# A change to a kernel

A Trainium2 kernel in raw Bass. Each change is traced through the code before it is run; then its result is given, and at the end why.

## The inputs

From the reference program:

~~~python
kernel_name = 'mk_sandwich_d1_jaxref_r8_49f40a'
~~~

The reference program's inputs, by name, type and shape:

~~~text
L0_attn_x: float32 [8, 512, 128]
L0_attn_w_qkv: float32 [128, 6144]
L0_attn_w_out: float32 [1024, 128]
L0_ffn_router_W: float32 [128, 15]
L0_ffn_router_b: float32 [15]
L0_ffn_sW1: float32 [128, 128]
L0_ffn_sb1: float32 [128]
L0_ffn_sW2: float32 [128, 128]
L0_ffn_sb2: float32 [128]
L0_ffn_eW1: float32 [15, 128, 128]
L0_ffn_eb1: float32 [15, 128]
L0_ffn_eW2: float32 [15, 128, 128]
L0_ffn_eb2: float32 [15, 128]
~~~

## The kernel

This version passes the check below. Parts that the changes do not touch are left out, as marked.

~~~python
import concourse.bass as bass
from concourse import mybir
from contextlib import ExitStack
P = 128
B, S, D = 8, 512, 128
H = 8
NT = S // P
E = 15
EA = E + 1
TOPK = 3
SCALE = float(D) ** -0.5
EPS = 1e-5
MASKED = -1e30
BIG = 3e38
F32 = mybir.dt.float32
F32R = mybir.dt.float32r
FFN_HEAD = 4
LOOP_HEAD = 6
P_GROUPS = [3], [2], [1, 0]
ROWS = [3, 2, 1, 0]
QKVS = dict(qu=0, ku=1, vu=2, q=3, k=4, v=5)
def castle_moe(nc, x, w_qkv, w_out, router_w, router_b, s_w1, s_b1, s_w2, s_b2, e_w1, e_b1, e_w2, e_b2, out):
    ALU, ACT, AX = mybir.AluOpType, mybir.ActivationFunctionType, mybir.AxisListType
    ctx = ExitStack()
    with ctx:
        def sb(name, shape, dt=F32):
            return ctx.enter_context(nc.sbuf_tensor(name, shape, dt))
        def sem(name):
            return ctx.enter_context(nc.semaphore(name))
        vu = sb("vu", [P, NT, H * D])
# ... lines 31 to 41 left out
        SILU_ROW = (NT - 1) * P
        SILU_SIZE = (NT - 1) * S + P
# ... lines 44 to 53 left out
        hidden = [late[:, n * 512:(n + 1) * 512] for n in range(2)]
        ffn, result, normed, x1 = (late[:, n * 512:(n + 1) * 512].rearrange("p (t n) -> p t n", t=NT) for n in range(2, 6))
# ... lines 56 to 60 left out
        w2 = sb("w2", [P, EA, D])
        b1_raw, b1 = sb("b1_raw", [EA, D]), sb("b1", [P, EA])
        b2 = sb("b2", [EA, D])
        rw, rb = sb("rw", [P, E]), sb("rb", [P, E])
        ident, quarter = sb("ident", [P, P]), sb("quarter", [P, NT, P])
# ... lines 66 to 78 left out
        logits, gates = sb("logits", [P, NT, E]), sb("gates", [P, NT, E])
        above, ties, rank = sb("above", [P, NT, E]), sb("ties", [P, NT, E]), sb("rank", [P, NT, E])
        tied, top8, n_above = sb("tied", [P, NT, E, E]), sb("top8", [P, NT, 8]), sb("n_above", [P, NT])
        cw, cw_t = sb("cw", [P, NT, EA]), sb("cw_t", [EA, S])
        bank = [ctx.enter_context(nc.psum_tensor(f"bank{n}", [P, 512], F32)) for n in range(8)]
        b_att, b_q, b_u, b_la = bank[0], bank[1], bank[2], bank[3]
        b_rows, b_pt = bank[4:6], bank[6:8]
        VALUES_V = [1, 3, 8, 9, 10, 11, 12, 13]
        VALUES_A = [0, 2, 4, 5, 6, 7, 14, 15]
        VALUE_BANK = [5, 4, 7, 5, 4, 7, 5, 4, 7, 0, 1, 4, 5, 7, 6, 0]
        def value_bank(k):
            return bank[VALUE_BANK[k]]
        names = """w_loaded x_loaded ffn_loaded res_loaded consts_made stored
            wt_made wt_moved_a wt_moved_v prod_made prod_hi prod_lo wu_hi_made w1_hi_made w1_lo_made splits_made silu_zeroed b1_made b1_moved
            xn_ready xt_made xt_moved xhi_made xlo_made x1_ready val_made val_hi val_moved_a val_moved_v
            q_made u_made qhi_made qlo_made u_moved quku_made tanh_la la_made su_made tanh_made silu_made silu_masked
            row_made row_maxed row_exped inv_made row_normed pt_made pt_hi pt_moved att_made att_moved atok_made
            stats_made mv_made var_ready rstd_ready x1n_ready normed_made yt_made yt_moved yhi_made ylo_made
            logits_made logits_shifted gates_exped route_step ties_ready ties_masked cw_ready cwt_made cwt_moved bias_made ffn_init
            hid_made hid_ready ye_made ye_added result_ready""".split()
        s = {n: sem(n) for n in names}
        for n in QKVS:
            s["w_" + n] = sem("w_" + n)
        def p_blocks(dst, src, rows):
            at = 0
            for i in rows:
                n = min(i + 1, NT - 1)
                yield (dst[:, i * P:i * P + 9 * P].rearrange("p (j q) -> p j q", j=3)[:, 0:n, 0:P] if i <= 1 else
                       dst[:, P:10 * P].rearrange("p (j q) -> p j q", j=3)[:, 0:n, (i - 1) * P:i * P],
                       src[:, at:at + n * P].rearrange("p (j q) -> p j q", q=P))
                at += (i + 1) * P
        def p_bank(h, n):
            return (b_pt[0], b_pt[1], b_u if h == H - 1 else b_q)[n]
        def normalise(dst, tiles, which=range(NT)):
            for t in which:
                last = nc.vector.tensor_scalar(dst[:, t, :], tiles[t], mv[:, t, 0:1], rstd[:, t:t + 1], ALU.subtract, ALU.mult)
            return last
# ... lines 116 to 122 left out
        order = ["qu", "ku", "q", "k", "v"]
        PRODUCT_BANK = [4, 5, 6, 7, 2, 3]
        products = [("mu", 0, 1), ("mq", 2, 3), ("wv", 4, None)]
        prod_dst = dict(mu=(mu_hi, mu_lo), mq=(mq_hi, mq_lo), wv=(wv_hi, wv_lo))
        @block.sync
        def _(sp):
            sp.dma_start(x_in[:, :, :], xv[0]).then_inc(s["x_loaded"], 16)
            for n in ["vu"] + order:
                sp.dma_start(w_raw[n], w_qkv[:, QKVS[n] * 1024:(QKVS[n] + 1) * 1024]).then_inc(s["w_" + n], 16)
            sp.dma_start(wo_raw[:, :, :], w_out.rearrange("(h p) n -> p h n", p=P)).then_inc(s["w_loaded"], 16)
            sp.dma_start(w1_raw[:, 0:E, :], e_w1.rearrange("e d n -> d e n")).then_inc(s["ffn_loaded"], 16)
            sp.dma_start(w1_raw[:, E, :], s_w1).then_inc(s["ffn_loaded"], 16)
            sp.dma_start(w2[:, 0:E, :], e_w2.rearrange("e d n -> d e n")).then_inc(s["ffn_loaded"], 16)
            sp.dma_start(w2[:, E, :], s_w2).then_inc(s["ffn_loaded"], 16)
            sp.dma_start(b1_raw[0:E, :], e_b1).then_inc(s["ffn_loaded"], 16)
            sp.dma_start(b1_raw[E:EA, :], s_b1.rearrange("(a n) -> a n", a=1)).then_inc(s["ffn_loaded"], 16)
            sp.dma_start(b2[0:E, :], e_b2).then_inc(s["ffn_loaded"], 16)
            sp.dma_start(b2[E:EA, :], s_b2.rearrange("(a n) -> a n", a=1)).then_inc(s["ffn_loaded"], 16)
            sp.dma_start(rw[:, :], router_w).then_inc(s["ffn_loaded"], 16)
            sp.dma_start(rb[:, :], router_b.partition_broadcast(P)).then_inc(s["stored"], 16)
            def load_x(b):
                sp.wait_ge(s["xn_ready"], b)
                sp.dma_start(x_in[:, :, :], xv[b]).then_inc(s["x_loaded"], 16)
            def load_residual(b):
                sp.wait_ge(s["x1_ready"], b)
                sp.dma_start(x_res[:, :, :], xv[b]).then_inc(s["res_loaded"], 16)
            def store(b):
                sp.wait_ge(s["result_ready"], b + 1)
                sp.dma_start(ov[b], result[:, :, :]).then_inc(s["stored"], 16)
            load_x(1)
            sp.dma_start(x_res[:, :, :], xv[0]).then_inc(s["res_loaded"], 16)
            with sp.Fori(0, B - 2) as b:
                load_x(b + 2)
                load_residual(b + 1)
                store(b)
            load_residual(B - 1)
            store(B - 2)
            store(B - 1)
            sp.wait_ge(s["stored"], 16 * (B + 1))
        @block.gpsimd
        def _(pool):
# ... lines 164 to 179 left out
            def inv_sqrt(n):
                pool.wait_ge(s["var_ready"], n)
                g.tensor_tensor(rstd[:, :], var_eps[:, :], half_power[:, :], ALU.pow).then_inc(s["rstd_ready"], 1)
            def whole(dst, hi, lo):
                return g.tensor_tensor(dst, hi.bitcast(F32), lo.bitcast(F32), ALU.add)
            def whole_x(n):
                pool.wait_ge(s["xlo_made"], n)
                whole(xn_t[:, :], xn_hi[:, :], xn_lo[:, :]).then_inc(s["xt_moved"], 1)
            def whole_y(b):
                pool.wait_ge(s["ylo_made"], b + 1)
                whole(y_t[:, :], y_hi[:, :], y_lo[:, :]).then_inc(s["yt_moved"], 1)
            def finish(b):
                pool.wait_ge(s["stored"], 16 * b + 16)
                pool.wait_ge(s["normed_made"], 2 * b + 2)
                g.tensor_tensor(result[:, :, :], normed[:, :, :], x1[:, :, :], ALU.add).then_inc(s["result_ready"], 1)
            def add_attention(b):
                pool.wait_ge(s["res_loaded"], 16 * b + 16)
                pool.wait_ge(s["normed_made"], 2 * b + 1)
                g.tensor_tensor(x1[:, :, :], normed[:, :, :], x_res[:, :, :], ALU.add).then_inc(s["x1_ready"], 1)
            def mask_silu(h):
                pool.reg_add(silu_count, silu_count, 1)
                pool.wait_ge(s["consts_made"], 8)
                pool.wait_ge(s["silu_made"], silu_count)
                g.affine_select(out=diag[h % 2], in_=diag[h % 2], compare_op=ALU.is_ge, fill=MASKED, base=0,
                                pattern=[[0, NT], [-1, P]], channel_multiplier=1).then_inc(s["silu_masked"], 1)
            def head(b, h, masks=True, norm=None):
                for n, i in enumerate(ROWS):
                    pool.reg_add(row_count, row_count, 1)
                    pool.wait_ge(s["consts_made"], 8)
                    pool.wait_ge(s["inv_made"], row_count)
                    g.tensor_scalar(probs[i], probs[i], row_inv[:, i:i + 1], 1.0,
                                    ALU.mult, ALU.mult).then_inc(s["row_normed"], 1)
                if norm is not None:
                    inv_sqrt(norm)
                if masks:
                    mask_silu(h + 1)
            def mask_ties(b):
                pool.wait_ge(s["ties_ready"], b + 1)
                pairs = [P, NT, E, E]
                g.tensor_tensor(tied[:, :, :, :], ties[:, :, :].unsqueeze(2).to_broadcast(pairs),
                                lower[:, :, :].unsqueeze(1).to_broadcast(pairs), ALU.mult).then_inc(s["ties_masked"], 1)
# ... lines 221 to 232 left out
            with pool.Fori(0, B - 1) as b:
# ... lines 234 to 237 left out
                mask_silu(0)
                add_attention(b)
                for h in range(LOOP_HEAD):
                    head(b + 1, h, norm={0: 4 * b + 4, FFN_HEAD: 4 * b + 5}.get(h))
                    if h == 1:
                        whole_y(b)
                    if h == 2:
                        mask_ties(b)
                    if h == FFN_HEAD + 1:
                        finish(b)
            for h in range(LOOP_HEAD, H):
# ... lines 249 to 255 left out
        def _(pe):
            mm = nc.tensor.matmul
            def mm3(dst, a_hi, a_lo, c_hi, c_lo, start=True, stop=True, skip=False):
                mm(dst, a_lo, c_hi, start=start, stop=False, skip_group_check=skip)
                mm(dst, a_hi, c_lo, start=False, stop=False, skip_group_check=skip)
                return mm(dst, a_hi, c_hi, start=False, stop=stop, skip_group_check=skip)
            def tile(t):
                return slice(t * P, (t + 1) * P)
            def transpose_x():
                for t in range(NT):
                    last = nc.tensor.transpose(b_q[:, tile(t)], xn[:, t, :], ident[:, :])
                last.then_inc(s["xt_made"], 1)
# ... lines 268 to 282 left out
            def wait_values(k, b):
                if k in VALUES_V:
                    pe.wait_ge(s["val_moved_v"], len(VALUES_V) * b + VALUES_V.index(k) + 1)
                else:
                    pe.wait_ge(s["val_moved_a"], len(VALUES_A) * b + VALUES_A.index(k) + 1)
            def project_u(h):
                c = slice(h * D, (h + 1) * D)
                mm3(b_u[:, :], mu_hi[:, c], mu_lo[:, c], xn_hi[:, :], xn_lo[:, :]).then_inc(s["u_made"], 1)
            def project_q(h):
                c = slice(h * D, (h + 1) * D)
                mm3(b_q[:, :], mq_hi[:, c], mq_lo[:, c], xn_hi[:, :], xn_lo[:, :]).then_inc(s["q_made"], 1)
            def lookahead_logits(g1, first_of=None):
                pe.wait_ge(s["u_moved"], g1)
                if first_of is not None:
                    pe.wait_ge(s["xt_moved"], first_of + 1)
                if not isinstance(g1, int) or g1 > 1:
                    pe.wait_ge(s["silu_made"], g1 - 1)
                for t in range(NT):
                    last = mm(b_la[:, tile(t)], xn_t[:, tile(t)], qu_t[:, tile(t)], start=True, stop=True)
                last.then_inc(s["quku_made"], 1)
            def lookahead_sum(h, g1):
                pe.wait_ge(s["la_made"], g1)
                for t in range(NT):
                    last = mm(b_la[:, tile(t)], la_t[:, t, :], vu[:, t, h * D:(h + 1) * D], start=True, stop=True)
                last.then_inc(s["su_made"], 1)
            def score_row(n):
                i = ROWS[n]
                w = (i + 1) * P
                mm3(b_rows[n % 2][:, 0:w], q_hi[:, tile(i)], q_lo[:, tile(i)], xn_hi[:, 0:w], xn_lo[:, 0:w])\
                    .then_inc(s["row_made"], 1)
            def transpose_rows(rows, dst, signal=True):
                at = 0
                for i in rows:
                    for j in range(i + 1):
                        last = nc.tensor.transpose(dst[:, at:at + P], probs[i][:, tile(j)], ident[:, :])
                        at += P
                last.then_inc(s["pt_made"], 1)
# ... lines 320 to 327 left out
            def hidden_layer(e):
                mm3(b_rows[e % 2][:, :], w1_hi[:, e, :], w1_lo[:, e, :], y_hi[:, :], y_lo[:, :]).then_inc(s["hid_made"], 1)
            def output_layer(b, e):
                pe.wait_ge(s["hid_ready"], EA * b + e + 1)
                if e == 1:
                    pe.wait_ge(s["ffn_init"], b + 1)
                if e >= 2:
                    pe.wait_ge(s["ye_added"], EA * b + e - 1)
                for t in range(NT):
                    last = mm(b_pt[e % 2][:, tile(t)], hidden[e % 2][:, tile(t)], w2[:, e, :], start=True, stop=True)
                last.then_inc(s["ye_made"], 1)
            pe.wait_ge(s["consts_made"], 8)
            for k in range(10):
                m, half = k // 2, k % 2
                if half == 0:
                    pe.wait_ge(s["w_" + order[m]], 16)
                if k >= 4:
                    pe.wait_ge(s["wt_moved_a" if k % 2 == 0 else "wt_moved_v"], (k - 4) // 2 + 1)
                for n in range(4):
                    c = (half * 4 + n) * D
# ... lines 348 to 361 left out
                        last = mm(bank[PRODUCT_BANK[k]][:, tile(n)], w_t[:, left, h * D:(h + 1) * D], rhs, start=True, stop=True)
                    last.then_inc(s["prod_made"], 1)
                    k += 1
            def head(b, h, finishing=None):
                g0 = H * b + h
                pe.wait_ge(s["qlo_made"], g0 + 1)
                if h == 0:
                    wait_values(11, b)
                score_row(0)
                if h == 0:
                    wait_values(12, b)
                score_row(1)
                if h < H - 1:
                    lookahead_logits(g0 + 2)
                if h >= 2:
                    pe.wait_ge(s["pt_moved"], 3 * g0 - 1)
                    attend(h - 1, 2)
                    attend(h - 1, 3)
# ... lines 380 to 390 left out
                if h:
                    pe.wait_ge(s["pt_moved"], 3 * g0)
                    attend(h - 1, 0)
                if h == H - 1 and not isinstance(b, int):
# ... lines 395 to 399 left out
                    lookahead_sum(h + 1, g0 + 2)
                    project_q(h + 1)
                if finishing is not None and h == 2:
                    pe.wait_ge(s["logits_shifted"], finishing + 1)
                pe.wait_ge(s["row_normed"], 4 * g0 + 1)
                if h == 0:
                    wait_values(14, b)
# ... lines 407 to 425 left out
            def transpose_x1n(b, dst):
                pe.wait_ge(s["x1n_ready"], b + 1)
                for t in range(NT):
                    last = nc.tensor.transpose(dst[:, tile(t)], x1n[:, t, :], ident[:, :])
                last.then_inc(s["yt_made"], 1)
            def router_logits(b):
                pe.wait_ge(s["yt_moved"], b + 1)
                for t in range(NT):
                    c = slice(t * 16, t * 16 + E)
                    last = mm(b_u[:, c], y_t[:, tile(t)], rw[:, :], start=True, stop=True)
                last.then_inc(s["logits_made"], 1)
            def experts(b):
                pe.wait_ge(s["cw_ready"], b + 1)
                if not isinstance(b, int):
                    pe.wait_ge(s["u_moved"], H * b + H + FFN_HEAD + 2)
                for t in range(NT):
                    last = nc.tensor.transpose(b_u[0:EA, tile(t)], cw[:, t, :], ident[:, :])
                last.then_inc(s["cwt_made"], 1)
                pe.wait_ge(s["w1_lo_made"], 2)
                pe.wait_ge(s["b1_moved"], 1)
                hidden_layer(0)
                hidden_layer(1)
                pe.wait_ge(s["cwt_moved"], b + 1)
                if not isinstance(b, int):
                    pe.wait_ge(s["pt_moved"], 3 * (H * b + H + FFN_HEAD) - 1)
                for t in range(NT):
                    last = mm(b_pt[1][:, tile(t)], cw_t[:, tile(t)], b2[:, :], start=True, stop=True)
                last.then_inc(s["bias_made"], 1)
                for e in range(EA):
                    output_layer(b, e)
                    if e + 2 < EA:
                        hidden_layer(e + 2)
            def attend_last(b):
                pe.wait_ge(s["pt_moved"], 3 * (H * b + H))
                for j in range(NT):
                    last = attend(H - 1, j)
                last.then_inc(s["att_made"], 1)
            def attention_tokens(b):
                pe.wait_ge(s["att_moved"], b + 1)
                for t in range(NT):
                    last = nc.tensor.transpose(b_pt[0][:, tile(t)], att_t[:, tile(t)], ident[:, :])
                last.then_inc(s["atok_made"], 1)
# ... lines 468 to 487 left out
            with pe.Fori(0, B - 1) as b:
# ... lines 489 to 512 left out
                for h in range(FFN_HEAD):
                    head(b + 1, h, finishing=b)
                pe.wait_ge(s["qlo_made"], H * (b + 1) + FFN_HEAD + 1)
                experts(b)
                for h in range(FFN_HEAD, LOOP_HEAD):
                    head(b + 1, h)
            for h in range(LOOP_HEAD, H):
                head(B - 1, h)
            attend_last(B - 1)
# ... lines 522 to 526 left out
        def _(act):
            a = nc.scalar.activation
            def move_x(n):
                act.wait_ge(s["xt_made"], n)
                a(xn_hi[:, :], b_q[:, :], ACT.Copy).then_inc(s["xhi_made"], 1)
            def move_values(k, made):
                act.wait_ge(s["val_made"], made)
                t, half = (k % 8) // 2, k % 2
                c = slice(half * 512, half * 512 + 512)
                if 8 <= k < 14:
                    a(vp_hi[:, t, c], value_bank(k)[:, :], ACT.Copy).then_inc(s["val_hi"], 1)
                else:
                    a(vu[:, t, c] if k < 8 else vp_last[:, c], value_bank(k)[:, :], ACT.Copy).then_inc(s["val_moved_a"], 1)
            def move_u(g1):
                act.wait_ge(s["u_made"], g1)
                a(qu_t[:, :], b_u[:, :], ACT.Copy).then_inc(s["u_moved"], 1)
            def q_high(g1):
                act.wait_ge(s["q_made"], g1)
                a(q_hi[:, :], b_q[:, :], ACT.Copy).then_inc(s["qhi_made"], 1)
            def tanh_logits(g1):
                act.wait_ge(s["quku_made"], g1)
                a(b_la[:, :], b_la[:, :], ACT.Tanh, scale=0.5).then_inc(s["tanh_la"], 1)
            def tanh_sums(g1):
                act.wait_ge(s["su_made"], g1)
                a(tanh_su[:, :, :], b_la[:, :].rearrange("p (t q) -> p t q", t=NT), ACT.Tanh, scale=-1.0)\
                    .then_inc(s["tanh_made"], 1)
# ... lines 553 to 564 left out
            def head(b, h, finishing=None):
                g0 = H * b + h
                for n, i in enumerate(ROWS):
                    act.wait_ge(s["row_maxed"], 4 * g0 + n + 1)
                    a(probs[i], probs[i], ACT.Exp, bias=neg_max[:, i:i + 1], scale=-1.0,
                      accum_out=row_sum[:, i:i + 1]).then_inc(s["row_exped"], 1)
                    if n == 0 and h < H - 1:
                        tanh_logits(g0 + 2)
                    if n == 1 and h == 0:
                        move_values(14, 16 * b + 15)
                if finishing is not None and h == 1:
                    move_x1n(finishing, b_u)
                if h < H - 1:
                    tanh_sums(g0 + 2)
                    q_high(g0 + 2)
                    if h == 0:
                        move_values(15, 16 * b + 16)
                elif not isinstance(b, int):
                    move_x(b + 2)
                if finishing is not None and h == 2:
                    exp_gates(finishing)
                for n, rows in enumerate(P_GROUPS):
                    if n == 2 and h < H - 2:
                        move_u(g0 + 3)
                    act.wait_ge(s["pt_made"], 3 * g0 + n + 1)
                    if 3 in rows:
                        a(p_last[h % 2], b_pt[0][:, 3 * P:4 * P], ACT.Copy)
                    for dst, src in p_blocks(p_hi[h % 2], p_bank(h, n), rows):
                        last = a(dst, src, ACT.Copy)
                    last.then_inc(s["pt_hi"], 1)
            def move_x1n(b, src):
                act.wait_ge(s["yt_made"], b + 1)
                a(y_hi[:, :], src[:, :], ACT.Copy).then_inc(s["yhi_made"], 1)
            def exp_gates(b):
                act.wait_ge(s["logits_shifted"], b + 1)
                a(gates[:, :, :], logits[:, :, :], ACT.Exp).then_inc(s["gates_exped"], 1)
            def relu(b, e):
                act.wait_ge(s["hid_made"], EA * b + e + 1)
                a(hidden[e % 2][:, :], b_rows[e % 2][:, :], ACT.Relu, bias=b1[:, e:e + 1]).then_inc(s["hid_ready"], 1)
            def experts(b):
                act.wait_ge(s["cwt_made"], b + 1)
                a(cw_t[:, :], b_u[0:EA, :], ACT.Copy).then_inc(s["cwt_moved"], 1)
                for e in range(EA):
                    relu(b, e)
            for k in (0, 2, 4, 5, 6, 7):
                move_values(k, k + 1)
            move_u(1)
# ... lines 612 to 652 left out
        def _(dve):
            v = nc.vector
            norm_count, row_count = dve.alloc_register("norm_count"), dve.alloc_register("row_count")
            step_count = dve.alloc_register("step_count")
            dve.reg_mov(norm_count, 0)
            dve.reg_mov(row_count, 0)
            def norm_stats(tiles, which=range(NT)):
                for t in which:
                    last = v.bn_stats(stats[:, t, :], tiles[t])
                if t == NT - 1:
                    last.then_inc(s["stats_made"], 1)
            def norm_aggregate():
                dve.reg_add(norm_count, norm_count, 1)
                dve.wait_ge(s["consts_made"], 8)
                dve.wait_ge(s["stats_made"], norm_count)
                for t in range(NT):
                    last = v.bn_aggr(mv[:, t, :], stats[:, t, :])
                last.then_inc(s["mv_made"], 1)
                dve.wait_ge(s["mv_made"], norm_count)
                v.tensor_scalar(var_eps[:, :], mv[:, :, 1], EPS, None, ALU.add).then_inc(s["var_ready"], 1)
            def low_part(dst, src, hi):
                return v.tensor_tensor(dst, src, hi.bitcast(F32), ALU.subtract)
            def x_low(n):
                dve.wait_ge(s["xhi_made"], n)
                low_part(xn_lo[:, :], b_q[:, :], xn_hi[:, :]).then_inc(s["xlo_made"], 1)
            def move_values(k, made):
                dve.wait_ge(s["val_made"], made)
                v.tensor_copy(vu[:, k // 2, 512:1024], value_bank(k)[:, :]).then_inc(s["val_moved_v"], 1)
            def value_low(k, b):
                dve.wait_ge(s["val_hi"], 6 * b + k - 7)
                t, half = (k % 8) // 2, k % 2
                c = slice(half * 512, half * 512 + 512)
                low_part(vp_lo[:, t, c], value_bank(k)[:, :], vp_hi[:, t, c]).then_inc(s["val_moved_v"], 1)
            def p_low(h, n, made):
                dve.wait_ge(s["pt_hi"], made)
                rows = P_GROUPS[n]
                for (dst, src), (hi, _) in zip(p_blocks(p_lo[h % 2], p_bank(h, n), rows), p_blocks(p_hi[h % 2], p_bank(h, n), rows)):
                    last = low_part(dst, src, hi)
                last.then_inc(s["pt_moved"], 1)
            def q_low(g1):
                dve.wait_ge(s["qhi_made"], g1)
                low_part(q_lo[:, :], b_q[:, :], q_hi[:, :]).then_inc(s["qlo_made"], 1)
            def lookahead(g1):
                dve.wait_ge(s["tanh_la"], g1)
                v.scalar_tensor_tensor(la_t[:, :, :], b_la[:, :].rearrange("p (t q) -> p t q", t=NT), 1.0,
                                       quarter[:, :, :], ALU.add, ALU.mult).then_inc(s["la_made"], 1)
            def silu(g1, h):
                dve.wait_ge(s["silu_zeroed"], 1)
                dve.wait_ge(s["tanh_made"], g1)
                v.scalar_tensor_tensor(diag[h % 2], tanh_su[:, :, :], 1.0, b_la[:, :].rearrange("p (t q) -> p t q", t=NT),
                                       ALU.subtract, ALU.mult).then_inc(s["silu_made"], 1)
# ... lines 704 to 722 left out
            def max_row(n, h):
                i = ROWS[n]
                w = (i + 1) * P
                dve.reg_add(row_count, row_count, 1)
                dve.wait_ge(s["consts_made"], 8)
                dve.wait_ge(s["row_made"], row_count)
                v.tensor_tensor_reduce(out=probs[i], in0=b_rows[n % 2][:, 0:w], in1=neg_silu[h % 2][i],
                                       scale=-1.0, scalar=BIG, op0=ALU.add, op1=ALU.min,
                                       accum_out=neg_max[:, i:i + 1]).then_inc(s["row_maxed"], 1)
            def invert_sum(n, g0):
                i = ROWS[n]
                dve.wait_ge(s["row_exped"], 4 * g0 + n + 1)
                v.reciprocal(row_inv[:, i:i + 1], row_sum[:, i:i + 1]).then_inc(s["inv_made"], 1)
            def head(b, h, finishing=None, finished=None):
                g0 = H * b + h
                dve.wait_ge(s["silu_masked"], g0 + 1)
                max_row(0, h)
                max_row(1, h)
                if h not in (0, FFN_HEAD) or (h and isinstance(b, int)):
                    p_low(h - 1, 2, 3 * g0)
                invert_sum(0, g0)
                stat_tiles, norm, ended = None, None, None
                if finishing is not None and h == 0:
                    dve.wait_ge(s["x1_ready"], finishing + 1)
                    stat_tiles, norm = x1_tiles, (x1n, x1_tiles, 4 * finishing + 4)
                if finishing is not None and h == 1:
                    ended = x1n, x1_tiles, s["x1n_ready"]
                if finished is not None and h == FFN_HEAD:
                    stat_tiles, norm = ffn_tiles, (normed, ffn_tiles, 4 * finished + 5)
                if finished is not None and h == FFN_HEAD + 1:
                    ended = normed, ffn_tiles, s["normed_made"]
                if h == H - 2 and not isinstance(b, int):
                    dve.wait_ge(s["x_loaded"], 16 * b + 32)
                    stat_tiles, norm = x_tiles, (xn, x_tiles, 4 * b + 2)
                if h == H - 1 and not isinstance(b, int):
                    ended = xn, x_tiles, s["xn_ready"]
                if stat_tiles:
                    norm_stats(stat_tiles, (0, 1))
                if ended:
                    normalise(ended[0], ended[1], (2, 3)).then_inc(ended[2], 1)
                if h < H - 1:
                    lookahead(g0 + 2)
                invert_sum(1, g0)
                max_row(2, h)
                max_row(3, h)
                if stat_tiles:
                    norm_stats(stat_tiles, (2, 3))
                if finishing is not None and h == 2:
                    shift_logits(finishing)
                if finishing is not None and h == 3:
                    choose_experts(finishing)
                invert_sum(2, g0)
                invert_sum(3, g0)
                if stat_tiles:
                    norm_aggregate()
                if finishing is not None and h == 1:
                    x1n_low(finishing, b_u)
                if h < H - 1:
                    silu(g0 + 2, h + 1)
                    q_low(g0 + 2)
                elif not isinstance(b, int):
                    x_low(b + 2)
                p_low(h, 0, 3 * g0 + 1)
                p_low(h, 1, 3 * g0 + 2)
                if norm:
                    dve.wait_ge(s["rstd_ready"], norm[2])
                    normalise(norm[0], norm[1], (0, 1))
                if h == H - 1 or (h == FFN_HEAD - 1 and not isinstance(b, int)):
                    p_low(h, 2, 3 * g0 + 3)
                if finishing is not None and h == 2:
                    route_softmax(finishing)
                    compare_gates()
            def x1n_low(b, src):
                dve.wait_ge(s["yhi_made"], b + 1)
                low_part(y_lo[:, :], src[:, :], y_hi[:, :]).then_inc(s["ylo_made"], 1)
            wide, pairs = [P, NT, E], [P, NT, E, E]
            dve.reg_mov(step_count, 0)
            def step(ins):
                ins.then_inc(s["route_step"], 1)
                dve.reg_add(step_count, step_count, 1)
                dve.wait_ge(s["consts_made"], 8)
                dve.wait_ge(s["route_step"], step_count)
            def shift_logits(b):
                dve.wait_ge(s["stored"], 16)
                dve.wait_ge(s["logits_made"], b + 1)
                raw = b_u[:, 0:NT * 16].rearrange("p (t e) -> p t e", t=NT)[:, :, 0:E]
                step(v.tensor_tensor(logits[:, :, :], raw, rb[:, :].unsqueeze(1).to_broadcast(wide), ALU.add))
                step(v.tensor_reduce(top[:, :], logits[:, :, :], AX.X, ALU.max))
                v.tensor_tensor(logits[:, :, :], logits[:, :, :], top[:, :].unsqueeze(2).to_broadcast(wide), ALU.subtract)\
                    .then_inc(s["logits_shifted"], 1)
            def route_softmax(b):
                dve.wait_ge(s["gates_exped"], b + 1)
                step(v.tensor_reduce(route_sum[:, :], gates[:, :, :], AX.X, ALU.add))
                step(v.reciprocal(route_inv[:, :], route_sum[:, :]))
                step(v.tensor_tensor(gates[:, :, :], gates[:, :, :], route_inv[:, :].unsqueeze(2).to_broadcast(wide), ALU.mult))
            def compare_gates():
                for t in range(NT):
                    last = v.max(top8[:, t, :], gates[:, t, :])
                step(last)
                kth = top8[:, :, TOPK - 1:TOPK].to_broadcast(wide)
                v.tensor_tensor(above[:, :, :], gates[:, :, :], kth, ALU.is_gt)
                step(v.tensor_tensor(ties[:, :, :], gates[:, :, :], kth, ALU.is_equal))
                v.tensor_reduce(n_above[:, :], above[:, :, :], AX.X, ALU.add).then_inc(s["ties_ready"], 1)
            def choose_experts(b):
                dve.wait_ge(s["ties_masked"], b + 1)
                step(v.tensor_reduce(rank[:, :, :], tied[:, :, :, :], AX.X, ALU.add))
                step(v.tensor_tensor(rank[:, :, :], rank[:, :, :], n_above[:, :].unsqueeze(2).to_broadcast(wide), ALU.add))
                step(v.scalar_tensor_tensor(ties[:, :, :], rank[:, :, :], float(TOPK), ties[:, :, :], ALU.is_lt, ALU.mult))
                step(v.tensor_tensor(ties[:, :, :], ties[:, :, :], above[:, :, :], ALU.add))
                v.tensor_tensor(cw[:, :, 0:E], ties[:, :, :], gates[:, :, :], ALU.mult).then_inc(s["cw_ready"], 1)
            def experts(b):
                dve.wait_ge(s["bias_made"], b + 1)
                v.tensor_copy(ffn[:, :, :], b_pt[1][:, :].rearrange("p (t n) -> p t n", t=NT)).then_inc(s["ffn_init"], 1)
                dve.wait_ge(s["ffn_init"], b + 1)
                for e in range(EA):
                    dve.wait_ge(s["ye_made"], EA * b + e + 1)
                    if e:
                        dve.wait_ge(s["ye_added"], EA * b + e)
                    for t in range(NT):
                        last = v.scalar_tensor_tensor(ffn[:, t, :], b_pt[e % 2][:, t * P:(t + 1) * P], cw[:, t, e:e + 1],
                                                      ffn[:, t, :], ALU.mult, ALU.add)
                    last.then_inc(s["ye_added"], 1)
                dve.wait_ge(s["ye_added"], EA * b + EA)
            def move_attention(b):
                dve.wait_ge(s["att_made"], b + 1)
                v.tensor_copy(att_t[:, :], b_att[:, :]).then_inc(s["att_moved"], 1)
            def norm_attention(b, n):
                dve.wait_ge(s["rstd_ready"], n)
                normalise(normed, att_tiles).then_inc(s["normed_made"], 1)
# ... lines 852 to 891 left out
            norm_attention(last_b, 4 * last_b + 2)
            dve.wait_ge(s["res_loaded"], 16 * last_b + 16)
            dve.wait_ge(s["normed_made"], 2 * last_b + 1)
            v.tensor_tensor(x1[:, :, :], normed[:, :, :], x_res[:, :, :], ALU.add).then_inc(s["x1_ready"], 1)
            dve.wait_ge(s["x1_ready"], last_b + 1)
            norm_stats(x1_tiles)
            norm_aggregate()
            dve.wait_ge(s["rstd_ready"], 4 * last_b + 3)
            normalise(x1n, x1_tiles).then_inc(s["x1n_ready"], 1)
            x1n_low(last_b, b_u)
            shift_logits(last_b)
            route_softmax(last_b)
            compare_gates()
            choose_experts(last_b)
            experts(last_b)
            norm_stats(ffn_tiles)
            norm_aggregate()
            dve.wait_ge(s["rstd_ready"], 4 * last_b + 4)
            normalise(normed, ffn_tiles).then_inc(s["normed_made"], 1)
            dve.wait_ge(s["stored"], 16 * last_b + 16)
            dve.wait_ge(s["normed_made"], 2 * last_b + 2)
            v.tensor_tensor(result[:, :, :], normed[:, :, :], x1[:, :, :], ALU.add).then_inc(s["result_ready"], 1)
_INS = ["x", "w_qkv", "w_out", "router_W", "router_b", "sW1", "sb1", "sW2", "sb2", "eW1", "eb1", "eW2", "eb2"]
def kernel(**inputs):
# ... lines 916 to 920 left out
    for n in _INS:
        a = np.ascontiguousarray(inputs[("L0_attn_" if n in _INS[:3] else "L0_ffn_") + n])
        arrays[f"in_{n}"] = a
        args.append(nc.dram_tensor(f"in_{n}", a.shape, F32, kind="ExternalInput").ap())
    args.append(nc.dram_tensor("out", (B, S, D), F32, kind="ExternalOutput").ap())
# ... lines 926 to 928 left out
~~~

## The check

Each version is built for the chip and then run in the instruction-level simulator with its race detector on. The run must end, and the outputs must be finite and agree with the reference within bounds. A version can fail by a data race, a semaphore race, a deadlock, NaN or inf, wrong values, a read of memory that it has not written, or a refusal by the build. The simulator fills memory that was never written with NaN and refuses most reads of bytes that still belong to an earlier tile.

## Change 1, to the kernel above

~~~diff
--- before.py
+++ after.py
@@ -86,6 +86,9 @@
         VALUES_V = [1, 3, 8, 9, 10, 11, 12, 13]
         VALUES_A = [0, 2, 4, 5, 6, 7, 14, 15]
         VALUE_BANK = [5, 4, 7, 5, 4, 7, 5, 4, 7, 0, 1, 4, 5, 7, 6, 0]
+        YE_BANK = [bank[6], bank[7], bank[3], bank[1]]
+        CW_BEFORE, BIAS_BEFORE = 3, 5
+        b_cw = bank[2]
         def value_bank(k):
             return bank[VALUE_BANK[k]]
         names = """w_loaded x_loaded ffn_loaded res_loaded consts_made stored
@@ -94,7 +97,7 @@
             q_made u_made qhi_made qlo_made u_moved quku_made tanh_la la_made su_made tanh_made silu_made silu_masked
             row_made row_maxed row_exped inv_made row_normed pt_made pt_hi pt_moved att_made att_moved atok_made
             stats_made mv_made var_ready rstd_ready x1n_ready normed_made yt_made yt_moved yhi_made ylo_made
-            logits_made logits_shifted gates_exped route_step ties_ready ties_masked cw_ready cwt_made cwt_moved bias_made ffn_init
+            logits_made logits_moved logits_shifted gates_exped route_step ties_ready ties_masked cw_ready cwt_made cwt_moved bias_made bias_added
             hid_made hid_ready ye_made ye_added result_ready""".split()
         s = {n: sem(n) for n in names}
         for n in QKVS:
@@ -127,7 +130,7 @@
         @block.sync
         def _(sp):
             sp.dma_start(x_in[:, :, :], xv[0]).then_inc(s["x_loaded"], 16)
-            for n in ["vu"] + order:
+            for n in order[0:2] + ["vu"] + order[2:]:
                 sp.dma_start(w_raw[n], w_qkv[:, QKVS[n] * 1024:(QKVS[n] + 1) * 1024]).then_inc(s["w_" + n], 16)
             sp.dma_start(wo_raw[:, :, :], w_out.rearrange("(h p) n -> p h n", p=P)).then_inc(s["w_loaded"], 16)
             sp.dma_start(w1_raw[:, 0:E, :], e_w1.rearrange("e d n -> d e n")).then_inc(s["ffn_loaded"], 16)
@@ -202,8 +205,10 @@
                 pool.wait_ge(s["silu_made"], silu_count)
                 g.affine_select(out=diag[h % 2], in_=diag[h % 2], compare_op=ALU.is_ge, fill=MASKED, base=0,
                                 pattern=[[0, NT], [-1, P]], channel_multiplier=1).then_inc(s["silu_masked"], 1)
-            def head(b, h, masks=True, norm=None):
+            def head(b, h, masks=True, norm=None, routing=None):
                 for n, i in enumerate(ROWS):
+                    if n == 2 and routing is not None:
+                        mask_ties(routing)
                     pool.reg_add(row_count, row_count, 1)
                     pool.wait_ge(s["consts_made"], 8)
                     pool.wait_ge(s["inv_made"], row_count)
@@ -238,11 +243,9 @@
                 mask_silu(0)
                 add_attention(b)
                 for h in range(LOOP_HEAD):
-                    head(b + 1, h, norm={0: 4 * b + 4, FFN_HEAD: 4 * b + 5}.get(h))
+                    head(b + 1, h, norm={0: 4 * b + 4, FFN_HEAD: 4 * b + 5}.get(h), routing=b if h == 3 else None)
                     if h == 1:
                         whole_y(b)
-                    if h == 2:
-                        mask_ties(b)
                     if h == FFN_HEAD + 1:
                         finish(b)
             for h in range(LOOP_HEAD, H):
@@ -329,12 +332,15 @@
                 mm3(b_rows[e % 2][:, :], w1_hi[:, e, :], w1_lo[:, e, :], y_hi[:, :], y_lo[:, :]).then_inc(s["hid_made"], 1)
             def output_layer(b, e):
                 pe.wait_ge(s["hid_ready"], EA * b + e + 1)
-                if e == 1:
-                    pe.wait_ge(s["ffn_init"], b + 1)
-                if e >= 2:
-                    pe.wait_ge(s["ye_added"], EA * b + e - 1)
-                for t in range(NT):
-                    last = mm(b_pt[e % 2][:, tile(t)], hidden[e % 2][:, tile(t)], w2[:, e, :], start=True, stop=True)
+                if e < 4 and not isinstance(b, int):
+                    if e == 2:
+                        pe.wait_ge(s["silu_made"], H * b + H + FFN_HEAD + 1)
+                    else:
+                        pe.wait_ge(s["pt_moved"], 3 * (H * b + H + FFN_HEAD) - {0: 2, 1: 1, 3: 0}[e])
+                if e >= 4:
+                    pe.wait_ge(s["ye_added"], EA * b + e - 3)
+                for t in range(NT):
+                    last = mm(YE_BANK[e % 4][:, tile(t)], hidden[e % 2][:, tile(t)], w2[:, e, :], start=True, stop=True)
                 last.then_inc(s["ye_made"], 1)
             pe.wait_ge(s["consts_made"], 8)
             for k in range(10):
@@ -400,7 +406,7 @@
                     lookahead_sum(h + 1, g0 + 2)
                     project_q(h + 1)
                 if finishing is not None and h == 2:
-                    pe.wait_ge(s["logits_shifted"], finishing + 1)
+                    pe.wait_ge(s["logits_moved"], finishing + 1)
                 pe.wait_ge(s["row_normed"], 4 * g0 + 1)
                 if h == 0:
                     wait_values(14, b)
@@ -434,24 +440,28 @@
                     c = slice(t * 16, t * 16 + E)
                     last = mm(b_u[:, c], y_t[:, tile(t)], rw[:, :], start=True, stop=True)
                 last.then_inc(s["logits_made"], 1)
-            def experts(b):
+            def transpose_gates(b):
                 pe.wait_ge(s["cw_ready"], b + 1)
                 if not isinstance(b, int):
                     pe.wait_ge(s["u_moved"], H * b + H + FFN_HEAD + 2)
                 for t in range(NT):
-                    last = nc.tensor.transpose(b_u[0:EA, tile(t)], cw[:, t, :], ident[:, :])
+                    last = nc.tensor.transpose(b_cw[0:EA, tile(t)], cw[:, t, :], ident[:, :])
                 last.then_inc(s["cwt_made"], 1)
+            def gated_biases(b):
+                pe.wait_ge(s["cwt_moved"], b + 1)
+                for t in range(NT):
+                    last = mm(b_cw[:, tile(t)], cw_t[:, tile(t)], b2[:, :], start=True, stop=True)
+                last.then_inc(s["bias_made"], 1)
+            def experts(b):
                 pe.wait_ge(s["w1_lo_made"], 2)
                 pe.wait_ge(s["b1_moved"], 1)
                 hidden_layer(0)
                 hidden_layer(1)
-                pe.wait_ge(s["cwt_moved"], b + 1)
-                if not isinstance(b, int):
-                    pe.wait_ge(s["pt_moved"], 3 * (H * b + H + FFN_HEAD) - 1)
-                for t in range(NT):
-                    last = mm(b_pt[1][:, tile(t)], cw_t[:, tile(t)], b2[:, :], start=True, stop=True)
-                last.then_inc(s["bias_made"], 1)
                 for e in range(EA):
+                    if e == CW_BEFORE:
+                        transpose_gates(b)
+                    if e == BIAS_BEFORE:
+                        gated_biases(b)
                     output_layer(b, e)
                     if e + 2 < EA:
                         hidden_layer(e + 2)
@@ -602,9 +612,10 @@
                 act.wait_ge(s["hid_made"], EA * b + e + 1)
                 a(hidden[e % 2][:, :], b_rows[e % 2][:, :], ACT.Relu, bias=b1[:, e:e + 1]).then_inc(s["hid_ready"], 1)
             def experts(b):
-                act.wait_ge(s["cwt_made"], b + 1)
-                a(cw_t[:, :], b_u[0:EA, :], ACT.Copy).then_inc(s["cwt_moved"], 1)
                 for e in range(EA):
+                    if e == CW_BEFORE + 2:
+                        act.wait_ge(s["cwt_made"], b + 1)
+                        a(cw_t[:, :], b_cw[0:EA, :], ACT.Copy).then_inc(s["cwt_moved"], 1)
                     relu(b, e)
             for k in (0, 2, 4, 5, 6, 7):
                 move_values(k, k + 1)
@@ -653,7 +664,9 @@
         def _(dve):
             v = nc.vector
             norm_count, row_count = dve.alloc_register("norm_count"), dve.alloc_register("row_count")
-            step_count = dve.alloc_register("step_count")
+            step_count, logit_count = dve.alloc_register("step_count"), dve.alloc_register("logit_count")
+            dve.reg_mov(step_count, 0)
+            dve.reg_mov(logit_count, 0)
             dve.reg_mov(norm_count, 0)
             dve.reg_mov(row_count, 0)
             def norm_stats(tiles, which=range(NT)):
@@ -735,11 +748,18 @@
                 v.reciprocal(row_inv[:, i:i + 1], row_sum[:, i:i + 1]).then_inc(s["inv_made"], 1)
             def head(b, h, finishing=None, finished=None):
                 g0 = H * b + h
+                routing = h if finishing is not None else None
                 dve.wait_ge(s["silu_masked"], g0 + 1)
                 max_row(0, h)
+                if routing == 3:
+                    largest_gates()
                 max_row(1, h)
+                if routing == 3:
+                    compare_gates()
                 if h not in (0, FFN_HEAD) or (h and isinstance(b, int)):
                     p_low(h - 1, 2, 3 * g0)
+                if routing == 3:
+                    count_above()
                 invert_sum(0, g0)
                 stat_tiles, norm, ended = None, None, None
                 if finishing is not None and h == 0:
@@ -764,14 +784,16 @@
                     lookahead(g0 + 2)
                 invert_sum(1, g0)
                 max_row(2, h)
+                if routing == 2:
+                    add_router_bias(finishing)
                 max_row(3, h)
+                if routing == 2:
+                    max_logit()
                 if stat_tiles:
                     norm_stats(stat_tiles, (2, 3))
-                if finishing is not None and h == 2:
-                    shift_logits(finishing)
-                if finishing is not None and h == 3:
-                    choose_experts(finishing)
                 invert_sum(2, g0)
+                if routing == 2:
+                    shift_logits()
                 invert_sum(3, g0)
                 if stat_tiles:
                     norm_aggregate()
@@ -782,65 +804,106 @@
                     q_low(g0 + 2)
                 elif not isinstance(b, int):
                     x_low(b + 2)
+                if routing == 2:
+                    sum_gates(finishing)
+                if routing == 3:
+                    rank_ties(finishing)
                 p_low(h, 0, 3 * g0 + 1)
+                if routing == 2:
+                    invert_gate_sum()
+                if routing == 3:
+                    rank_all()
                 p_low(h, 1, 3 * g0 + 2)
+                if routing == 2:
+                    scale_gates()
+                if routing == 3:
+                    keep_first_ties()
                 if norm:
                     dve.wait_ge(s["rstd_ready"], norm[2])
                     normalise(norm[0], norm[1], (0, 1))
                 if h == H - 1 or (h == FFN_HEAD - 1 and not isinstance(b, int)):
                     p_low(h, 2, 3 * g0 + 3)
-                if finishing is not None and h == 2:
-                    route_softmax(finishing)
-                    compare_gates()
+                if routing == 3:
+                    choose_experts()
             def x1n_low(b, src):
                 dve.wait_ge(s["yhi_made"], b + 1)
                 low_part(y_lo[:, :], src[:, :], y_hi[:, :]).then_inc(s["ylo_made"], 1)
             wide, pairs = [P, NT, E], [P, NT, E, E]
-            dve.reg_mov(step_count, 0)
             def step(ins):
                 ins.then_inc(s["route_step"], 1)
                 dve.reg_add(step_count, step_count, 1)
+            def wait_step():
                 dve.wait_ge(s["consts_made"], 8)
                 dve.wait_ge(s["route_step"], step_count)
-            def shift_logits(b):
+            def add_router_bias(b):
                 dve.wait_ge(s["stored"], 16)
                 dve.wait_ge(s["logits_made"], b + 1)
                 raw = b_u[:, 0:NT * 16].rearrange("p (t e) -> p t e", t=NT)[:, :, 0:E]
-                step(v.tensor_tensor(logits[:, :, :], raw, rb[:, :].unsqueeze(1).to_broadcast(wide), ALU.add))
+                v.tensor_tensor(logits[:, :, :], raw, rb[:, :].unsqueeze(1).to_broadcast(wide), ALU.add)\
+                    .then_inc(s["logits_moved"], 1)
+                dve.reg_add(logit_count, logit_count, 1)
+            def max_logit():
+                dve.wait_ge(s["consts_made"], 8)
+                dve.wait_ge(s["logits_moved"], logit_count)
                 step(v.tensor_reduce(top[:, :], logits[:, :, :], AX.X, ALU.max))
+            def shift_logits():
+                wait_step()
                 v.tensor_tensor(logits[:, :, :], logits[:, :, :], top[:, :].unsqueeze(2).to_broadcast(wide), ALU.subtract)\
                     .then_inc(s["logits_shifted"], 1)
-            def route_softmax(b):
+            def sum_gates(b):
                 dve.wait_ge(s["gates_exped"], b + 1)
                 step(v.tensor_reduce(route_sum[:, :], gates[:, :, :], AX.X, ALU.add))
+            def invert_gate_sum():
+                wait_step()
                 step(v.reciprocal(route_inv[:, :], route_sum[:, :]))
+            def scale_gates():
+                wait_step()
                 step(v.tensor_tensor(gates[:, :, :], gates[:, :, :], route_inv[:, :].unsqueeze(2).to_broadcast(wide), ALU.mult))
-            def compare_gates():
+            def largest_gates():
+                wait_step()
                 for t in range(NT):
                     last = v.max(top8[:, t, :], gates[:, t, :])
                 step(last)
+            def compare_gates():
                 kth = top8[:, :, TOPK - 1:TOPK].to_broadcast(wide)
+                wait_step()
                 v.tensor_tensor(above[:, :, :], gates[:, :, :], kth, ALU.is_gt)
                 step(v.tensor_tensor(ties[:, :, :], gates[:, :, :], kth, ALU.is_equal))
+            def count_above():
+                wait_step()
                 v.tensor_reduce(n_above[:, :], above[:, :, :], AX.X, ALU.add).then_inc(s["ties_ready"], 1)
-            def choose_experts(b):
+            def rank_ties(b):
                 dve.wait_ge(s["ties_masked"], b + 1)
                 step(v.tensor_reduce(rank[:, :, :], tied[:, :, :, :], AX.X, ALU.add))
+            def rank_all():
+                wait_step()
                 step(v.tensor_tensor(rank[:, :, :], rank[:, :, :], n_above[:, :].unsqueeze(2).to_broadcast(wide), ALU.add))
+            def keep_first_ties():
+                wait_step()
                 step(v.scalar_tensor_tensor(ties[:, :, :], rank[:, :, :], float(TOPK), ties[:, :, :], ALU.is_lt, ALU.mult))
+            def choose_experts():
+                wait_step()
                 step(v.tensor_tensor(ties[:, :, :], ties[:, :, :], above[:, :, :], ALU.add))
+                wait_step()
                 v.tensor_tensor(cw[:, :, 0:E], ties[:, :, :], gates[:, :, :], ALU.mult).then_inc(s["cw_ready"], 1)
             def experts(b):
-                dve.wait_ge(s["bias_made"], b + 1)
-                v.tensor_copy(ffn[:, :, :], b_pt[1][:, :].rearrange("p (t n) -> p t n", t=NT)).then_inc(s["ffn_init"], 1)
-                dve.wait_ge(s["ffn_init"], b + 1)
+                dve.wait_ge(s["cw_ready"], b + 1)
                 for e in range(EA):
+                    if e == BIAS_BEFORE:
+                        dve.wait_ge(s["ye_added"], EA * b + e)
+                        dve.wait_ge(s["bias_made"], b + 1)
+                        v.tensor_tensor(ffn[:, :, :], b_cw[:, :].rearrange("p (t n) -> p t n", t=NT), ffn[:, :, :], ALU.add)\
+                            .then_inc(s["bias_added"], 1)
+                        dve.wait_ge(s["bias_added"], b + 1)
+                    elif e:
+                        dve.wait_ge(s["ye_added"], EA * b + e)
                     dve.wait_ge(s["ye_made"], EA * b + e + 1)
-                    if e:
-                        dve.wait_ge(s["ye_added"], EA * b + e)
                     for t in range(NT):
-                        last = v.scalar_tensor_tensor(ffn[:, t, :], b_pt[e % 2][:, t * P:(t + 1) * P], cw[:, t, e:e + 1],
-                                                      ffn[:, t, :], ALU.mult, ALU.add)
+                        made, weight = YE_BANK[e % 4][:, t * P:(t + 1) * P], cw[:, t, e:e + 1]
+                        if e == 0:
+                            last = v.tensor_scalar(ffn[:, t, :], made, weight, None, ALU.mult)
+                        else:
+                            last = v.scalar_tensor_tensor(ffn[:, t, :], made, weight, ffn[:, t, :], ALU.mult, ALU.add)
                     last.then_inc(s["ye_added"], 1)
                 dve.wait_ge(s["ye_added"], EA * b + EA)
             def move_attention(b):
@@ -899,10 +962,19 @@
             dve.wait_ge(s["rstd_ready"], 4 * last_b + 3)
             normalise(x1n, x1_tiles).then_inc(s["x1n_ready"], 1)
             x1n_low(last_b, b_u)
-            shift_logits(last_b)
-            route_softmax(last_b)
+            add_router_bias(last_b)
+            max_logit()
+            shift_logits()
+            sum_gates(last_b)
+            invert_gate_sum()
+            scale_gates()
+            largest_gates()
             compare_gates()
-            choose_experts(last_b)
+            count_above()
+            rank_ties(last_b)
+            rank_all()
+            keep_first_ties()
+            choose_experts()
             experts(last_b)
             norm_stats(ffn_tiles)
             norm_aggregate()
~~~

### Trace

1. The hunks in order.
   - Names: `YE_BANK` is banks 6, 7, 3, 1, that is `b_pt[0]`, `b_pt[1]`, `b_la`, `b_q`; `b_cw` is bank 2, that is `b_u`. `CW_BEFORE`=3, `BIAS_BEFORE`=5.
   - Semaphores: `ffn_init` goes; `logits_moved` and `bias_added` come.
   - sync: the `vu` weight load moves behind `qu`, `ku`.
   - gpsimd: `mask_ties` moves into head 3, before its third row.
   - PE `output_layer`: four banks, new waits on `silu_made`, `pt_moved`, and `ye_added` at distance 3.
   - PE head 2 waits for `logits_moved`.
   - PE `experts`: the gate transpose goes to e=3, the biases to e=5, both in bank 2.
   - ACT `experts`: the `cw_t` copy moves before `relu(5)`.
   - DVE: the routing is cut into small steps spread over heads 2 and 3; `logit_count` is a new register.
   - DVE `experts`: e=0 writes `ffn`, the bias is added at e=5.
   - DVE tail: the same steps in a straight line.

2. The weight order. Each load has its own semaphore, `s["w_" + n]`, so the reorder does not let increments mix. The waiter of `w_vu` and any aliasing of `w_raw` are in lines left out.

3. `mask_ties` in pool head 3. Could it lock? It waits `ties_ready`, raised by `count_above` after `max_row(1)` and before `invert_sum(0)` on DVE. Pool rows 0 and 1 need `inv_made` from `invert_sum(0)` and `(1)`, which need only `row_exped`. DVE then meets `rank_ties`, waiting `ties_masked`, after `invert_sum(3)`. Pool's masking asks nothing later of DVE. No cycle is seen.

4. Routing in head 2. `add_router_bias` waits `logits_made`, raises `logits_moved`; `max_logit` waits `logit_count`, which was raised by one per batch, so 1, 2, ... 8 match. `shift_logits` calls `wait_step` for `top`. `sum_gates` waits `gates_exped`; ACT's `exp_gates` comes after `q_high(g0 + 2)`, whose `q_made` is issued by `project_q` before PE's `logits_moved` wait. DVE has already passed `silu` and `q_low` by then. The chain closes.

5. Same-engine reads in the split steps. The Trainium skill's Vector engine page says the DRAIN does not make a same-engine read-after-write safe, so each pair needs a wait. `scale_gates` waits for `route_inv`; `largest_gates` for `gates`; `compare_gates` for `top8`; `count_above` for `ties`, the instruction after `above`, on an in-order queue; `rank_all`, `keep_first_ties` and both halves of `choose_experts` each call `wait_step`. `rank_all` reads `n_above`: `ties_masked` follows `ties_ready`. Closed.

6. Starts of the four banks in the loop. Set G = H*b+H+4, the index of head 4 of b+1; for b=0, G=12. Head 3 has index 11 and raises `pt_moved` to 34, 35, 36.
   - e=0 waits 3G-2 = 34: group 0 left bank 6.
   - e=1 waits 35: group 1 left bank 7.
   - e=3 waits 36: group 2 left `b_q`; `p_low(h, 2)` runs inside head 3 for `FFN_HEAD - 1`.
   - e=2 waits `silu_made` 13 = G+1; head 3 calls `silu(g0 + 2, ...)` with 11+2 = 13, the last reader of `b_la`.

   All four entries are ordered.

7. Reuse in the middle. e=4 waits `ye_added` EA*b+1, so e=0 has been read from bank 6. e=9 waits EA*b+6, so e=5 has been read from bank 7. e=15 waits EA*b+12, so e=11 has been read from bank 1. Distance four is right within the loop.

8. Bank 2. `transpose_gates` waits `cw_ready` and `u_moved` G+2 = 14, raised by ACT `move_u(g0 + 3)` in head 3. ACT copies after `cwt_made`; `gated_biases` waits `cwt_moved`. ACT reaches the copy after `relu(4)`; `hidden_layer(4)` is issued after `output_layer(2)`, before anything that needs the copy. DVE reads after `bias_made`, and `output_layer(9)` waits for e=5's `ye_added`, behind that read. No deadlock and no early write.

9. DVE `experts`. e=0 waits `cw_ready` for the weights and `ye_made` EA*b+1; it writes `ffn` whole through `tensor_scalar`, so no old value enters. At e=5 the bias add follows `ye_added` EA*b+5 and precedes the next accumulation through `bias_added`. Each instruction takes one PSUM tensor input, which is legal.

10. The exit of the four banks: what does head 4 of b+1 write next, and has DVE finished reading? The last users are e=12 (bank 6), e=13 (bank 7), e=14 (bank 3), e=15 (bank 1). When PE issues e=15 it knows only `ye_added` EA*b+12. For b=0 that is 12, so reads of e=12 to 15 may be outstanding.

11. Follow PE into `head(b + 1, 4)`. First `pe.wait_ge(s["qlo_made"], g0 + 1)` with g0 = 12: value 13, already waited for before `experts(b)`. `score_row(0)` and `score_row(1)` write banks 4 and 5; their last readers are relus 14 and 15, closed by `hid_ready`. The printed `wait_values` calls are for h==0 only. Then `lookahead_logits(g0 + 2)`, g1 = 14: `pe.wait_ge(s["u_moved"], g1)` wants 14, already met at `transpose_gates`; `first_of` is None; `pe.wait_ge(s["silu_made"], g1 - 1)` wants 13, already met at e=2. It then writes `b_la[:, tile(t)]`, bank 3.

12. Does anything here follow DVE's read of e=14? That read is the `scalar_tensor_tensor` on `YE_BANK[2]`, completing as `ye_added` 15. PE holds 12. All three waits in step 11 were satisfied before the expert sweep ended, and ACT's `hid_ready` says nothing of DVE: `relu` waits only `hid_made`. So no chain orders the matmul after the read. In the old code bank 3 was not used by the experts, and banks 6 and 7 are re-entered by transposes behind `row_normed`, which follows DVE's `max_row` after `experts`.

13. Is it met in time as well? Between e=14's `ye_made` and the write, PE has e=15 and two score rows. DVE may still have e=13 to e=15, four PSUM instructions each, in a dependent chain. The PSUM page of the Trainium skill states that a TensorE write and a VectorE access to one bank and quadrant at once collide and are not arbitrated. Even without overlap the pair is unordered.

14. The other exits. Bank 1: `project_q(h + 1)` follows `lookahead_sum`, which waits `la_made` from DVE's head 4, after `experts`. Banks 6 and 7: behind `row_normed`. Those close. The straight-line tail has no next head.

15. Forecast: the routing split, the bias move and the bank entries hold. The remaining fault is the unordered PE write to bank 3 by `lookahead_logits` in head 4 against DVE's read of expert 14, in the first loop trip. The detector should report a data race before any wrong sum reaches the output.

Verdict before the run: it fails with a data race (chance of passing: 6 in 100).

### Result

The version failed with a data race.

~~~text
PsumBankConflict: PSUM bank conflict (core 0): PE WRITE(bank3) and the earlier DVE READ(bank3) both use PSUM bank 3, partitions 0-31, and nothing orders them: the earlier instruction is DVE instruction #394 and engine PE is only synchronized with DVE instructions through #382.
Prior Instruction I-3986 : DVE TensorScalarPtr out=[dt.float32@late_set+1408:[[3072, 128], [1, 128]]] in=[dt.float32@bank3_set+384:[[512, 128], [1, 128]], dt.float32@cw_set+62:[[64, 128], [1, 1]], dt.float32@late_set+1408:[[3072, 128], [1, 128]]] op0=AluOpType.mult reverse0=False op1=AluOpType.add reverse1=False apply_transpose=False is_tensor_scalar_addr=False is_scalar_tensor_tensor=True is_tensor_tensor_scan=False negate_second_output=False  update:S[ye_added]++1
Current Instruction I-1822 :  PE Matmult wait:S[silu_made]>=R[PE_tmp_1304] out=[dt.float32@bank3_set:[[512, 128], [1, 128]]] in=[dt.float32@qu_t_set:[[512, 128], [1, 128]], dt.float32@xn_t_set:[[512, 128], [1, 128]]] start_tensor_calc=True stop_tensor_calc=True tile_size=(128, 128) tile_position=(0, 0) 
~~~

## Trying a fix

Steps 10 to 12 found this. DVE #394 reads `bank3_set+384` with `cw_set+62`: tile 3, expert 14. PE's knowledge stops at #382, twelve instructions earlier, expert 11, or `ye_added` 12. I-1822 is `lookahead_logits`. Before it, head 4 must wait for count 15.

~~~diff
--- before.py
+++ after.py
@@ -378,4 +378,6 @@
                     wait_values(12, b)
                 score_row(1)
+                if h == FFN_HEAD and not isinstance(b, int):
+                    pe.wait_ge(s["ye_added"], EA * b - 1)
                 if h < H - 1:
                     lookahead_logits(g0 + 2)
~~~

Here `b` is already the next batch, so `EA * b - 1` is 15 for the first trip, the count after expert 14. DVE needs only products PE has issued, and its experts likely precede its head 4, whose statistics read `ffn`; no cycle follows. Expert 15's increment comes after the counted ones on DVE. Bank 1 stays behind `la_made`, banks 6 and 7 behind `row_normed`. A second fault in left-out lines is the main risk. Chance of passing: 87 in 100.

The patched version passed the check.

The run confirms that no fault the check reports is left; the patched version was not run on a chip. The patch cures the race: `EA * b - 1` in head 4 of the next batch counts through expert 14, the last read of bank 3, and leaves expert 15 uncounted. It gives up the overlap of `lookahead_logits` with that read. Where DVE's `experts` stands is a guess at left-out lines, marked "likely". No other printed place needs mending.

## Why change 1 failed

The deciding rule, from the PSUM page of the Trainium skill, is that a TensorE write and a VectorE access must not meet in the same bank and quadrant; the chip raises an error and does not arbitrate. An early matmul could also overwrite an unread result. Before the change the experts left bank 3 alone, so the wait on `silu_made` covered its last DVE reader. How often the two meet on a chip was not run.

The trace in hindsight. Step 12 decided it, after steps 10 and 11 had recounted the waits that PE holds. The run of change 1 bears out the count in step 10 and the stale `silu_made` wait in step 11.

Step 2 leaves the `vu` waiter and the `w_raw` aliasing to lines left out; the patched version keeps that load order and passes. Step 14 closes bank 1 through `la_made`, and the run agrees, since the patched version waits for fifteen experts and not sixteen. Its placing of DVE's `experts` before head 4, and of the transposes after `row_normed`, rests partly on left-out lines.

To carry over. When a rotation over PSUM banks is widened onto banks that other code owns, check each borrowed bank at its exit as well as its entry: the owner's next write must be ordered after the last borrowed read, by a wait on that read's increment or on one that follows it, directly or through other engines as `row_normed` does here. A wait that could already be met before that read does not order it.
